# A change to a kernel

A Trainium2 kernel in raw Bass. Each change is traced through the code before it is run; then its result is given, and at the end why.

## The inputs

The reference program's inputs, by name, type and shape:

~~~text
x: float32 [2, 512, 1024]
ctx_4096: float32 [2, 1024, 1024]
L0_attn_attn_qkvw: float32 [1024, 3072]
L0_attn_attn_qkvb: float32 [3072]
L0_attn_attn_ow: float32 [1024, 1024]
L0_attn_attn_ob: float32 [1024]
L0_xattn_x1_scale: float32 [1]
L0_xattn_x1_zp: float32 [1]
L0_xattn_x2_scale: float32 [1]
L0_xattn_x2_zp: float32 [1]
L0_ffn_W_base: float32 [1024, 1024]
L0_ffn_b_base: float32 [1024]
L0_ffn_W_router: float32 [8, 1024]
L0_ffn_A: float32 [8, 16, 1024]
L0_ffn_B: float32 [8, 1024, 16]
~~~

## The kernel

This version passes the check below. Parts that the changes do not touch are left out, as marked.

~~~python
import concourse.bass as bass
from concourse import mybir
from concourse.alu_op_type import AluOpType as ALU
from contextlib import ExitStack
def decoder_layer(nc, xT, x, wqkv, qkvb, ow, ob, ctx_in, scales, wbT, bb, art, bt, out):
    f32, f32r, bf16, f16, u32 = mybir.dt.float32, mybir.dt.float32r, mybir.dt.bfloat16, mybir.dt.float16, mybir.dt.uint32
    ACT = mybir.ActivationFunctionType
    AX = mybir.AxisListType.X
    P = 128
    H = x.shape[1]
    TOK = x.shape[0]
    NB = ctx_in.shape[0]
    S = TOK // NB
    KT = H // P
    HD = 32
    HPG = P // HD
    G = H // P
    QT = S // P
    NS = HPG * QT
    UNITS = G * NB
    SM_SCALE = float(HD) ** -0.5
    NE = 8
    ER = art.shape[2] - NE
    R = ER // NE
    SCALING = 32.0 / R
    EPS = 1e-5
    QMAX = 255.0
    MAGIC = 1.5 * 2.0 ** 23
    PACK_HI2, PACK_LO, SHIFT = HD, 2 * HD, 3 * HD
    NT = TOK // P
    PACK_INC = 6 * 16
    FIRST = KT - 1
    es = ExitStack()
    with es:
        KB = 1024
        base = 16512
        def at(name, off, shape, dt):
            return nc.alloc_sbuf_tensor_at(name, shape, dt, offset=base + int(off * KB))
# ... lines 39 to 48 left out
        qp = at("qp", 108, [P, 2, HPG, S], f32r)
        kp = at("kp", 124, [P, 2, HPG, S], f32r)
# ... lines 51 to 106 left out
        banks = [es.enter_context(nc.psum_tensor(f"bank{i}", [P, 512], f32)) for i in range(8)]
        PROJ0, PROJ1, ST0, CTX = 0, 1, 4, 6
        MAX = (2, 3, 7)
        LAST_ACT = 384
        def rows_bank(s):
            return CTX if isinstance(s, int) and s == UNITS else PROJ0
        def context_bank(u):
            return MAX[1] if isinstance(u, int) and u == UNITS - 2 else CTX
# ... lines 115 to 119 left out
        ctx_d = nc.dram_tensor("ctx_scratch", [H, TOK], f32).ap()
        c2_d = nc.dram_tensor("c2_scratch", [NB * KT, P, H], bf16).ap()
        x2_d = nc.dram_tensor("x2_scratch", [TOK, H], f32).ap()
        r_d = nc.dram_tensor("r_scratch", [NS, P], f32).ap()
# ... lines 124 to 128 left out
        names = """x_hi_ok x_lo_ok wq_hi wq_lo bias_in const_in w_in w_hi_ok w_split proj_done hi_ok lo_ok vT_ok vt_mm v_ok
        max_mm rowmax m_mm m_hi_ok m_ok shift_in st_mm exp_ok sum_ok pv_mm r_ok r_mm r_row_ok r_out r_in ctx_ok
        ctx_out const_ok idb_ok ctxq_in ctxq_1 ctxq_2 ctxq_ok c2_out ow_hi ow_lo wb_in const_w
        cs_mm corr_ok sc_ok
        cx_pool cx_hi_ok cx_lo_ok cx_split cx7_hi cx7_lo xr_ok a_half a_mm r1_half r1_ok st1 mv1 ve1 rstd1 nm1 x1_ok qp1 qp2 c1_ok tr_mm c1T_ok
        b_mm k1 kc_ok x1c_ok t_ok r2_ok st2 mv2 ve2 rstd2 nm2 x2_ok
        bt_in bt_hi_ok bt_ok art_in wb_hi wb_lo_even wb_lo_odd xt_mm xt_ok xthi_ok xtlo_ok h_mm rv1 rv2 rv3 re_ok
        rw1 weights comb_ok hw_ok hwt_mm hwthi_ok hwtlo_ok c_mm c_half xb_ok r3_ok st3 mv3 ve3 rstd3 nm3
        wv_hi o_ok o_first o_second r3_half passed plus_ok zero_sum ctx_added scale_q w_scaled""".split()
        sem = {n: es.enter_context(nc.semaphore(n)) for n in names}
        big_in = [[es.enter_context(nc.semaphore(f"big_in{b}_{k}")) for k in range(KT)] for b in range(NB)]
        c2_in = [es.enter_context(nc.semaphore(f"c2_in{b}")) for b in range(NB)]
        wv_in = es.enter_context(nc.semaphore("wv_in"))
        by_parity = {n: [es.enter_context(nc.semaphore(f"{n}_{q}")) for q in range(2)]
                     for n in ("a_in", "xr_in", "x2_in", "x2_out", "o_out")}
        packed = [es.enter_context(nc.semaphore(f"packed{j}")) for j in range(HPG)]
        block = es.enter_context(nc.Block())
        def steps_of(eng, step):
            step(0, 0, 0)
            step(1, 1, 0)
            step(2, 0, 1)
            step(3, 1, 1)
            with eng.Fori(2, G - 1) as g:
                step(2 * g, 0, g)
                step(2 * g + 1, 1, g)
            for s in range(UNITS - 2, UNITS + 2):
                step(s, s % 2, s // 2)
        def stages(s):
            if not isinstance(s, int):
                return True, True, True
            return s < UNITS, 1 <= s <= UNITS, s >= 2
        def divides(s):
            return not isinstance(s, int) or s >= 3
        def score_slot(n, second):
            return 6 + (34 * n + 14) // 15 if second else 2 + (38 * n + 14) // 15
        def transposed_slot(n, third):
            return 8 + (39 * n + 14) // 15 if third else 2 + 3 * n
        def raw_home(n):
            return n if n < 2 else 2 + n % 2
        def max_bank(s, n):
            return MAX[1 - n % 2] if isinstance(s, int) and s == UNITS else MAX[n % 3]
        def wait_alone(eng, semaphore, value):
            eng.wait_ge(semaphore, value)
            eng.sem_inc(sem["passed"], 1)
        def bank(i, lo=0, hi=512):
            return banks[i][:, lo:hi]
        @block.sync
        def _(sp):
            def load_x(b, k):
                sp.dma_start(big_raw[:, b, k], xT[k * P:(k + 1) * P, b * S:(b + 1) * S]).then_inc(big_in[b][k], 16)
# ... lines 179 to 189 left out
            def pack(s, par, j, which):
                rows = slice(j * HD, (j + 1) * HD)
                if which == "q":
                    parts = ((qp, 0, q_hi), (qp, PACK_HI2, q_lo), (qp, PACK_LO, q_hi))
                else:
                    parts = ((kp, 0, k_hi), (kp, PACK_HI2, k_hi), (kp, PACK_LO, k_lo))
                if not isinstance(s, int) or s >= 2:
                    sp.wait_ge(sem["st_mm"], NS * (s - 2) + QT * (j + 1))
                for dst, row, src in parts:
                    sp.dma_start(dst[row:row + HD, par, j, :].bitcast(f32), src[rows, :].bitcast(f32)).then_inc(packed[j], 16)
            def load_ow(h, projected):
                sp.wait_ge(sem["proj_done"], projected)
                for k in range(0, KT, KT // 2):
                    sp.dma_start(big_raw[:, h, k:k + KT // 2], ow_v[:, k:k + KT // 2, h * S:(h + 1) * S]).then_inc(big_in[h][k], 16)
            def load_c2(b):
                sp.wait_ge(sem["c2_out"], 16 * KT * (b + 1))
                sp.dma_start(c2[:, b], c2_d[b * KT:(b + 1) * KT].rearrange("k p n -> p k n")).then_inc(c2_in[b], 16)
            def load_tile(n):
                q, ks = n % 2, KT - 1 if n < NT // 2 else KT
                if 4 <= n < 6:
                    sp.wait_ge(sem["cx_lo_ok"], n - 1)
                elif n >= 6:
                    sp.wait_ge(sem["cx_split"], n - 5)
                sp.dma_start(cx_raw[raw_home(n)][:, 0:ks], ctx_v[:, 0:ks, n * P:(n + 1) * P]).then_inc(by_parity["a_in"][q], 16)
            def store_context(u, q, gu):
                wait_alone(sp, sem["ctx_ok"], u + 1)
                sp.dma_start(ctx_d[bass.ds(gu * P, P), q * S:(q + 1) * S], ctxs[:, :]).then_inc(sem["ctx_out"], 16)
            def store_recip(u):
                wait_alone(sp, sem["r_row_ok"], u + 1)
                if not isinstance(u, int) or u >= 1:
                    wait_alone(sp, sem["r_in"], 16 * HPG * u)
                sp.dma_start(r_d, r_row[:, :]).then_inc(sem["r_out"], 16)
            def spread_recip(u):
                wait_alone(sp, sem["r_out"], 16 * (u + 1))
                if not isinstance(u, int) or u >= 1:
                    wait_alone(sp, sem["ctx_ok"], u)
                for j in range(HPG):
                    sp.dma_start(r_all[j * HD:(j + 1) * HD, :], r_heads[j:j + 1, :].to_broadcast([HD, S])).then_inc(sem["r_in"], 16)
            def store_shift(s, par):
                sp.wait_ge(sem["m_ok"], s)
                for half in range(2):
                    sp.dma_start(qp[SHIFT + half:SHIFT + half + 1, 1 - par, :, :].rearrange("a j (t q) -> a (j t) q", q=P).bitcast(f32),
                                 m_row[:, half, :].bitcast(f32)).then_inc(sem["shift_in"], 16)
            def step(s, par, g):
                proj, maxima, finish = stages(s)
                if proj:
                    if not isinstance(s, int) or s >= 1:
                        wait_alone(sp, sem["ctxq_ok"], s)
                    sp.dma_start(c_raw[:, :], ctx_tiles[bass.ds(s, 1)].rearrange("a p n -> (a p) n")).then_inc(sem["ctxq_in"], 16)
                begin = isinstance(s, int) and s == 0
                def load_w():
                    if begin:
                        sp.wait_ge(sem["wq_lo"], KT)
                    wait_alone(sp, sem["w_split"], 3 * (g + 1) - 1 + FIRST)
                    sp.dma_start(w_raw[:].rearrange("p a k c -> p (a k c)"), wq_v[bass.ds(g + 1, 1)].rearrange("a p n -> (a p) n")).then_inc(sem["w_in"], 16)
                if proj and not begin and par == 0 and (not isinstance(s, int) or s < UNITS - 2):
                    load_w()
                if divides(s) and (not isinstance(s, int) or s < UNITS):
                    store_context(s - 3, 1 - par, g - 2 + par)
                if finish:
                    store_recip(s - 2)
                if proj:
                    wait_alone(sp, sem["lo_ok"], 2 * s + 1)
                    early = range(1 if begin else HPG if isinstance(s, int) and s < 2 else 2)
                    for j in early:
                        pack(s, par, j, "q")
                if isinstance(s, int) and s == UNITS - 1:
                    sp.wait_ge(sem["w_split"], 3 * G - 1 + FIRST)
# ... lines 258 to 296 left out
            def load_residual(n):
                q = n % 2
                if n >= 2:
                    sp.wait_ge(sem["r1_ok"], n - 1)
                sp.dma_start(xres[:, q, :], x[n * P:(n + 1) * P, :]).then_inc(by_parity["xr_in"][q], 16)
            def store_x2(n):
                sp.wait_ge(sem["x2_ok"], n + 1)
                sp.dma_start(x2_d[n * P:(n + 1) * P, :], qtmp[:, n % 2, :]).then_inc(by_parity["x2_out"][n % 2], 16)
            def load_x2(n, par):
                if not isinstance(n, int) or n >= 2:
                    sp.wait_ge(sem["xb_ok"], n - 1)
                    wait_alone(sp, sem["xt_mm"], n - 1)
                if isinstance(n, int):
                    sp.wait_ge(by_parity["x2_out"][par], 16 * (n // 2 + 1))
                sp.dma_start(x2s[:, par, :], x2_d[bass.ds(n * P, P), :]).then_inc(by_parity["x2_in"][par], 16)
            def store(n, par):
                wait_alone(sp, sem["o_ok"], n + 1)
                sp.dma_start(out[bass.ds(n * P, P), :], r3[:, par, :]).then_inc(by_parity["o_out"][par], 16)
# ... lines 315 to 321 left out
            load_c2(0)
            sp.wait_ge(sem["st_mm"], NS * (UNITS - 1))
            load_residual(0)
            store_shift(UNITS, 0)
# ... lines 326 to 377 left out
            for q in range(2):
                sp.wait_ge(by_parity["o_out"][q], 16 * NT // 2 + 16 * q)
        @block.tensor
        def _(pe):
            def split_mm(dst, lhs, rhs, k, last_k, first=None):
                for n, (a, b) in enumerate(((0, 0), (0, 1), (1, 0))):
                    mm = nc.tensor.matmul(dst, lhs[a], rhs[b], start=(k == 0 and n == 0) if first is None else False,
                                          stop=(k == last_k and n == 2))
                return mm
            FIRST_HALVES = ((0, 0), (1, 0), (0, 1), (1, 1))
            def out_group(n, h, k):
# ... lines 389 to 412 left out
                home = n if n < 2 else 2 + n % 2
                mm = split_mm(bank(out_banks[n][h]), (cx_hi[home][:, k, :], cx_lo[home][:, k, :]),
                              (big_hi[:, h, k], big_lo[:, h, k]), k, KT - 1)
                if k == KT - 1:
                    mm.then_inc(sem["a_mm" if h else "a_half"], 1)
            def step(s, par, g):
# ... lines 419 to 421 left out
                def transpose_v():
                    pe.wait_ge(sem["vT_ok"], s)
                    pe.wait_ge(sem["lo_ok"], 2 * s)
                    if not isinstance(s, int) or s >= 2:
                        pe.wait_ge(sem["m_ok"], s - 1)
                        pe.wait_ge(sem["r_row_ok"], s - 1)
                    if isinstance(s, int) and s == 1:
                        pe.wait_ge(sem["const_ok"], 1)
                    for t in range(QT):
                        mm = nc.tensor.transpose(bank(PROJ0, t * P, (t + 1) * P), vT[:, t * P:(t + 1) * P], ident[:, :])
                    mm.then_inc(sem["vt_mm"], 1)
                def project(n):
                    piece, k = n // KT, n % KT
                    dst = bank(ST0 if (first or second) and piece == 2 else PROJ1 if piece != 1 else PROJ0)
                    if first:
                        if piece == 0:
# ... lines 438 to 460 left out
                def score(n):
                    j, t = n // QT, n % QT
                    if t == 0:
                        pe.wait_ge(packed[j], PACK_INC * s)
                    if n >= 2 and isinstance(s, int) and s == UNITS:
                        pe.wait_ge(sem["sum_ok"], NS * (s - 1) + n - 1)
                    elif n >= 3:
                        pe.wait_ge(sem["sum_ok"], NS * (s - 1) + n - 2)
                    elif n == 0 and (not isinstance(s, int) or s >= 2):
                        pe.wait_ge(sem["sum_ok"], NS * (s - 1))
                    nc.tensor.matmul(bank(max_bank(s, n)), qp[0:SHIFT, 1 - par, j, t * P:(t + 1) * P],
                                     kp[0:SHIFT, 1 - par, j, :], start=True, stop=True).then_inc(sem["max_mm"], 1)
                def columns_to_rows():
                    pe.wait_ge(sem["lo_ok"], 2 * s + 2)
                    pe.wait_ge(sem["rowmax"], NS * s)
                    wait_alone(pe, sem["r_ok"], s)
                    nc.tensor.transpose(banks[PROJ0][0:3 * NS, 0:P], columns[:, :], ident[:, :]).then_inc(sem["m_mm"], 1)
                def maxima_to_rows():
                    pe.wait_ge(sem["rowmax"], NS * s)
                    pe.wait_ge(sem["r_row_ok"], s - 1)
                    nc.tensor.transpose(banks[rows_bank(s)][0:NS, 0:P], m_col, ident[:, :]).then_inc(sem["m_mm"], 1)
                def recip_to_rows():
                    pe.wait_ge(sem["r_ok"], s - 1)
                    pe.wait_ge(sem["m_ok"], s - 1)
                    nc.tensor.transpose(banks[CTX][0:NS, P:2 * P], r_col, ident[:, :]).then_inc(sem["r_mm"], 1)
                def score_t(n):
                    j, t = n // QT, n % QT
                    if n == 0:
                        pe.wait_ge(sem["shift_in"], 32 * (s - 1))
                        if isinstance(s, int) and s == 2:
                            pe.wait_ge(sem["plus_ok"], 1)
                            pe.wait_ge(sem["vT_ok"], 2)
                    if n >= 2:
                        pe.wait_ge(sem["exp_ok"], NS * (s - 2) + n - 1)
                    nc.tensor.matmul(bank(ST0 + n % 2), kp[0:SHIFT + 2, par, j, t * P:(t + 1) * P],
                                     qp[0:SHIFT + 2, par, j, :], start=True, stop=True).then_inc(sem["st_mm"], 1)
                def context():
                    pe.wait_ge(sem["v_ok"], s - 1)
                    pe.wait_ge(sem["r_row_ok"], s - 1)
                    if isinstance(s, int) and s == UNITS:
                        pe.wait_ge(sem["sum_ok"], NS * s - 1)
                    elif proj and divides(s):
                        pe.wait_ge(sem["ctx_ok"], s - 2)
                    for t in range(QT):
                        pe.wait_ge(sem["exp_ok"], NS * (s - 1) - QT + t + 1)
                        for j in range(HPG):
                            mm = nc.tensor.matmul(banks[context_bank(s - 2)][j * HD:(j + 1) * HD, :], v_nat[:, par, t, j * HD:(j + 1) * HD],
                                                  probs[:, j, t, :], start=(t == 0), stop=(t == QT - 1), skip_group_check=True)
                    mm.then_inc(sem["pv_mm"], 1)
                def scores_and_first_tiles():
                    groups = [(n, h, k) for n, h in FIRST_HALVES[0:3] for k in range(KT - 1)]
                    done = 0
                    for n in range(NS):
                        score(n)
                        score_t(n)
                        while NS * done < len(groups) * (n + 1):
                            out_group(*groups[done])
                            done += 1
                    maxima_to_rows()
                    context()
                def last_scores_and_first_tiles():
                    groups = [FIRST_HALVES[3] + (k,) for k in range(KT - 1)] + [(n, h, KT - 1) for n in range(2) for h in range(2)]
                    for done in range(2):
                        out_group(*groups[done])
                    recip_to_rows()
                    done = 2
                    for n in range(NS):
                        score_t(n)
                        while NS * done < len(groups) * (n + 2) and done < len(groups):
                            out_group(*groups[done])
                            done += 1
                    context()
# ... lines 533 to 565 left out
            def out_project(n, h):
                for k in range(KT):
                    out_group(n, h, k)
            def column_sums(b):
                pe.wait_ge(sem["ctx_added"], UNITS // NB * (b + 1))
                if b == 0:
                    pe.wait_ge(sem["ctx_ok"], UNITS)
                else:
                    pe.wait_ge(sem["r1_ok"], 5)
                for h in range(2):
                    mm = nc.tensor.matmul(bank(sum_banks[b][h]), ones16[:, :], c_sum[:, b, h * 512:(h + 1) * 512], start=True, stop=True)
                mm.then_inc(sem["cs_mm"], 1)
            def transpose_c1(m):
                pe.wait_ge(sem["c1_ok"], m + 1)
                if m == 0:
                    pe.wait_ge(sem["r1_half"], 3)
                else:
                    pe.wait_ge(sem["c1T_ok"], m)
                c1p = banks[c1_bank][:, :].bitcast(bf16)
                for k in range(KT):
                    mm = nc.tensor.transpose(c1p[:, k * P:(k + 1) * P], c1[:, k * P:(k + 1) * P], identb[:, :])
                mm.then_inc(sem["tr_mm"], 1)
            def context_product(m):
# ... lines 589 to 597 left out
                for h in range(2):
                    for k in range(KT):
                        mm = nc.tensor.matmul(bank(product_banks[h]), c1T[:, m % 2, k, :], c2[:, m // (NT // 2), k, h * 512:(h + 1) * 512],
                                              start=(k == 0), stop=(k == KT - 1))
                mm.then_inc(sem["b_mm"], 1)
            def transpose_x2(n, par, i):
# ... lines 604 to 612 left out
                for k in range(KT):
                    mm = nc.tensor.transpose(bank(into[k // 4], (k % 4) * P, (k % 4 + 1) * P), x2s[:, par, k * P:(k + 1) * P], ident[:, :])
                mm.then_inc(sem["xt_mm"], 1)
            def hidden(n):
                pe.wait_ge(sem["xt_ok"], n + 1)
                if isinstance(n, int) and n == 0:
                    pe.wait_ge(sem["art_in"], 16)
                else:
                    pe.wait_ge(sem["hw_ok"], n)
                for k in range(KT):
                    mm = nc.tensor.matmul(banks[hidden_bank][:, 0:ER + NE], x2T[:, k, :], art_sb[:, k, :], start=(k == 0), stop=(k == KT - 1))
                mm.then_inc(sem["h_mm"], 1)
            def base(n, par, h):
                if h == 0:
                    pe.wait_ge(sem["xtlo_ok"], n + 1)
                    if not isinstance(n, int) or n >= 2:
                        pe.wait_ge(sem["r3_ok"], n - 1)
                    elif n == 1:
                        pe.wait_ge(sem["r1_ok"], NT)
                for k in range(KT):
                    if isinstance(n, int) and n == 0:
                        pe.wait_ge(sem["wb_lo_odd" if k % 2 else "wb_lo_even"], h * KT // 2 + k // 2 + 1)
                    split_mm(bank(base_banks[par][h]), (x2T_hi[par][:, k, :], x2T_lo[par][:, k, :]),
                             (wb_hi[h][:, k], wb_lo[h][:, k]), k, -1)
            def last_quarters(n, par):
                for q in range(2):
                    dst = banks[x2_banks[q]][:, 0:256]
                    cols = slice(q * 256, (q + 1) * 256)
                    bt_cols = slice(512 + q * 256, 768 + q * 256)
                    for k in range(KT):
                        if q == 0 and k == 4:
                            experts(n, par, (0,))
                        split_mm(dst, (x2T_hi[par][:, k, :], x2T_lo[par][:, k, :]),
                                 (wb_hi[1][:, k, cols], wb_lo[1][:, k, cols]), k, -1)
                    mm = split_mm(dst, (hwT_hi[:, :], hwT_lo[:, :]), (bt_hi[:, bt_cols], bt_lo[:, bt_cols]), 0, 0, first=False)
                    mm.then_inc(sem["c_mm" if q else "c_half"], 1)
            def transpose_hw(n):
                pe.wait_ge(sem["hw_ok"], n + 1)
                if not isinstance(n, int) or n >= 1:
                    pe.wait_ge(sem["hwtlo_ok"], n)
                    if isinstance(n, int) and n == 1:
                        pe.wait_ge(sem["c1T_ok"], NT)
                else:
                    pe.wait_ge(sem["c1T_ok"], NT - 1)
                nc.tensor.transpose(banks[hw_bank][:, 0:P], hw[:, :], ident[:, :]).then_inc(sem["hwt_mm"], 1)
            def experts(n, par, halves=(0, 1)):
                pe.wait_ge(sem["hwtlo_ok"], n + 1)
                if isinstance(n, int) and n == 0:
                    pe.wait_ge(sem["bt_ok"], 1)
                for h in halves:
                    cols = slice(h * 512, (h + 1) * 512)
                    mm = split_mm(bank(base_banks[par][h]), (hwT_hi[:, :], hwT_lo[:, :]), (bt_hi[:, cols], bt_lo[:, cols]), 0, 0, first=False)
                mm.then_inc(sem["c_mm" if h else "c_half"], 1)
# ... lines 666 to 721 left out
        def _(act):
            def split_x(b, ks):
                for k in ks:
                    act.wait_ge(big_in[b][k], 32 - 16 * b)
                    nc.scalar.activation(big_hi[:, b, k], big_raw[:, b, k], ACT.Identity).then_inc(sem["x_hi_ok"], 1)
# ... lines 727 to 731 left out
            def step(s, par, g):
                proj, maxima, finish = stages(s)
                prev = not isinstance(s, int) or s >= 1
                def exp_scores(i):
                    j, t = i // QT, i % QT
                    act.wait_ge(sem["st_mm"], NS * (s - 2) + i + 1)
                    if i == 0 and (not isinstance(s, int) or s >= 3):
                        act.wait_ge(sem["pv_mm"], s - 2)
                    nc.scalar.activation(probs[:, j, t, :], bank(ST0 + i % 2), ACT.Exp).then_inc(sem["exp_ok"], 1)
                def exp_sum(n):
                    act.wait_ge(sem["rowmax"], NS * (s - 1) + n + 1)
                    nc.scalar.activation(bank(max_bank(s, n)), bank(max_bank(s, n)), ACT.Exp, bias=m_col[:, n:n + 1],
                                         accum_out=l_col[:, 1 - par, n:n + 1]).then_inc(sem["sum_ok"], 1)
# ... lines 745 to 754 left out
                def pack_first_keys(j):
                    rows = slice(j * HD, (j + 1) * HD)
                    for row, src in ((0, k_hi), (PACK_HI2, k_hi), (PACK_LO, k_lo)):
                        act.dma_start(kp[row:row + HD, 0, j, :].bitcast(f32), src[rows, :].bitcast(f32)).then_inc(packed[j], 16)
                if not prev:
                    act.wait_ge(sem["lo_ok"], 2)
# ... lines 761 to 781 left out
            def split_cx(n):
                q = n % 2
                act.wait_ge(by_parity["a_in"][q], 16 * (n // 2 + 1))
                act.wait_ge(sem["a_mm"], n - 1)
                nc.scalar.activation(cx_hi[2 + q][:].rearrange("p k c -> p (k c)"), cx_raw[raw_home(n)][:].rearrange("p k c -> p (k c)"), ACT.Identity).then_inc(sem["cx_hi_ok"], 1)
            def normalise_x1(n):
                act.wait_ge(sem["nm1"], n + 1)
                nc.scalar.activation(x1s[n % 4][:, :], x1s[n % 4][:, :], ACT.Identity, scale=mv[:, 3 * (n % 2), 2:3], bias=mv[:, 3 * (n % 2), 3:4]).then_inc(sem["x1_ok"], 1)
                act.wait_ge(sem["x1_ok"], n + 1)
                if n >= 1:
                    act.wait_ge(sem["c1_ok"], n)
                else:
                    act.wait_ge(sem["pv_mm"], UNITS)
                nc.scalar.activation(quant[:, :], x1s[n % 4][:, :], ACT.Relu, scale=sc[:, 4:5], bias=sc[:, 1:2]).then_inc(sem["qp1"], 1)
            def centre_c1(n):
                act.wait_ge(sem["qp2"], n + 1)
                if n == 0:
                    act.wait_ge(sem["ctx_out"], 16 * (UNITS - 1))
                else:
                    act.wait_ge(sem["tr_mm"], n)
                if n >= 2:
                    act.wait_ge(sem["k1"], n - 1)
                nc.scalar.activation(c1[:, :], quant[:, :], ACT.Identity, bias=consts[:, 3:4], accum_out=c1_sum[:, n % 2:n % 2 + 1]).then_inc(sem["c1_ok"], 1)
            def copy_c1T(m):
                act.wait_ge(sem["tr_mm"], m + 1)
                if m >= 2:
                    act.wait_ge(sem["b_mm"], m - 1)
                nc.scalar.activation(c1T[:, m % 2].rearrange("p k c -> p (k c)"), banks[c1_bank][:, :].bitcast(bf16), ACT.Copy).then_inc(sem["c1T_ok"], 1)
            def scale_product(m):
                act.wait_ge(sem["b_mm"], m + 1)
                act.wait_ge(sem["kc_ok"], m + 1)
                if m >= 2:
                    act.wait_ge(by_parity["x2_out"][m % 2], 16 * (m // 2))
                for h in range(2):
                    last = nc.scalar.activation(qtmp[:, m % 2, h * 512:(h + 1) * 512], bank(product_banks[h]), ACT.Identity,
                                                scale=sc[:, 5:6], bias=kcol[:, 1:2])
                last.then_inc(sem["t_ok"], 1)
            def normalise_x2(m):
                act.wait_ge(sem["nm2"], m + 1)
                nc.scalar.activation(qtmp[:, m % 2, :], x1s[m % 4][:, :], ACT.Identity, scale=mv[:, 1 + m % 2, 2:3], bias=mv[:, 1 + m % 2, 3:4]).then_inc(sem["x2_ok"], 1)
            def round_wb(h, k):
                act.wait_ge(sem["wb_in"], 16 * (KT + 2 * h))
                if h == 0:
                    act.wait_ge(sem["b_mm"], NT // 2)
                else:
                    act.wait_ge(sem["a_mm"], NT)
                nc.scalar.activation(wb_hi[h][:, k], wb_raw[h][:, k], ACT.Identity).then_inc(sem["wb_hi"], 1)
            def copy_x2T(n, into=x2_banks):
                act.wait_ge(sem["xt_mm"], n + 1)
                if not isinstance(n, int) or n >= 1:
                    act.wait_ge(sem["h_mm"], n)
                    act.wait_ge(sem["xtlo_ok"], n)
                for h in range(2):
                    mm = nc.scalar.activation(x2T[:, 4 * h:4 * h + 4, :].rearrange("p k c -> p (k c)"), bank(into[h]), ACT.Copy)
                mm.then_inc(sem["xt_ok"], 1)
            def exp_logits(n):
                act.wait_ge(sem["rv3"], n + 1)
                nc.scalar.activation(rt[:, 8:16], rt[:, 0:8], ACT.Exp, bias=rt[:, 16:17]).then_inc(sem["re_ok"], 1)
            def normalise_out(n, par):
                act.wait_ge(sem["nm3"], n + 1)
                nc.scalar.activation(r3[:, par, :], r3[:, par, :], ACT.Identity, scale=mv[:, 0, 2:3], bias=mv[:, 0, 3:4]).then_inc(sem["o_ok"], 1)
# ... lines 843 to 904 left out
            def last_step(n, par, more):
                exp_logits(n)
                if more:
                    copy_x2T(n + 1)
                    normalise_out(n, par)
                    return
                act.wait_ge(sem["nm3"], n + 1)
                nc.scalar.activation(r3[:, par, 0:LAST_ACT], r3[:, par, 0:LAST_ACT], ACT.Identity, scale=mv[:, 0, 2:3], bias=mv[:, 0, 3:4]).then_inc(sem["o_first"], 1)
            last_step(3, 1, True)
            for i in range(2, NT // 2 - 1):
                last_step(2 * i, 0, True)
                last_step(2 * i + 1, 1, True)
            last_step(NT - 2, 0, True)
            last_step(NT - 1, 1, False)
        @block.gpsimd
        def _(pool):
            def split_w(g_next, piece, done):
                pool.wait_ge(sem["w_in"], 16 * g_next)
                wait_alone(pool, sem["proj_done"], done)
                if piece == 0:
                    nc.gpsimd.tensor_scalar(w_raw[:, 0], w_raw[:, 0], SM_SCALE, 0.0, ALU.mult, ALU.add).then_inc(sem["w_scaled"], 1)
                    wait_alone(pool, sem["w_scaled"], g_next)
                nc.gpsimd.tensor_scalar(w_hi[:, piece], w_raw[:, piece], 1.0, 0.0, ALU.mult, ALU.add).then_inc(sem["w_hi_ok"], 1)
                pool.wait_ge(sem["w_hi_ok"], 3 * g_next + piece + FIRST - 1)
                nc.gpsimd.tensor_tensor(w_lo[:, piece], w_raw[:, piece], w_hi[:, piece].bitcast(f32), ALU.subtract).then_inc(sem["w_split"], 1)
            def split_first_wk(k):
                pool.wait_ge(big_in[0][k], 32)
                nc.gpsimd.tensor_scalar(w_hi[:, 1, k], w_raw[:, 1, k], 1.0, 0.0, ALU.mult, ALU.add).then_inc(sem["w_hi_ok"], 1)
                pool.wait_ge(sem["w_hi_ok"], k + 1)
                nc.gpsimd.tensor_tensor(w_lo[:, 1, k], w_raw[:, 1, k], w_hi[:, 1, k].bitcast(f32), ALU.subtract).then_inc(sem["w_split"], 1)
            nc.gpsimd.memset(ident[:, :], 0.0).then_inc(sem["idb_ok"], 1)
            nc.gpsimd.memset(ones16[:, :], 1.0).then_inc(sem["idb_ok"], 1)
            nc.gpsimd.memset(columns[:, :], 0.0).then_inc(sem["idb_ok"], 1)
            nc.gpsimd.memset(consts[:, 0:1], -0.5).then_inc(sem["idb_ok"], 1)
            nc.gpsimd.iota(iota[:, :], [[1, NE]], channel_multiplier=0, allow_small_or_imprecise_dtypes=True).then_inc(sem["idb_ok"], 1)
            pool.wait_ge(sem["idb_ok"], 5)
            nc.gpsimd.affine_select(out=ident[:, :], in_=ident[:, :], compare_op=ALU.not_equal, fill=1.0,
                                    base=0, pattern=[[-1, P]], channel_multiplier=1).then_inc(sem["idb_ok"], 1)
            pool.wait_ge(sem["idb_ok"], 6)
            nc.gpsimd.tensor_copy(identb[:, :], ident[:, :]).then_inc(sem["const_ok"], 1)
            for k in range(KT):
                split_first_wk(k)
            pool.wait_ge(sem["wv_hi"], 1)
            nc.gpsimd.tensor_tensor(w_lo[:, 2], w_raw[:, 2], w_hi[:, 2].bitcast(f32), ALU.subtract).then_inc(sem["w_split"], 1)
            pool.wait_ge(sem["w_split"], FIRST + 2)
            nc.gpsimd.memset(kp[SHIFT:SHIFT + 2, :, :, :].bitcast(f32), 1.0).then_inc(sem["plus_ok"], 1)
            pool.wait_ge(sem["plus_ok"], 1)
            nc.gpsimd.memset(c_sum[:, :, :], 0.0).then_inc(sem["zero_sum"], 1)
            pool.wait_ge(sem["zero_sum"], 1)
            def add_context(s, b):
                wait_alone(pool, sem["ctxq_ok"], s + 1)
                if not isinstance(s, int) or s >= 1:
                    wait_alone(pool, sem["ctx_added"], s)
                nc.gpsimd.tensor_tensor(c_sum[:, b], c_sum[:, b], c_q[:, :], ALU.add).then_inc(sem["ctx_added"], 1)
            def split_ow(h, k):
                pool.wait_ge(big_in[h][k // 4 * 4], 48 - 16 * h)
                nc.gpsimd.tensor_scalar(big_hi[:, h, k], big_raw[:, h, k], 1.0, 0.0, ALU.mult, ALU.add).then_inc(sem["ow_hi"], 1)
                pool.wait_ge(sem["ow_hi"], h * KT + k + 1)
                nc.gpsimd.tensor_tensor(big_lo[:, h, k], big_raw[:, h, k], big_hi[:, h, k].bitcast(f32), ALU.subtract).then_inc(sem["ow_lo"], 1)
            def step(s, par, g, b):
                proj, maxima, finish = stages(s)
                split = proj and par == 1 and (not isinstance(s, int) or s < UNITS - 1)
                second = isinstance(s, int) and s == 1
                if second:
                    split_w(g + 1, 0, 3 * s + 1)
                if proj:
                    if isinstance(s, int) and s == UNITS - 1:
                        for k in range(KT // 2):
                            split_ow(0, k)
                    wait_alone(pool, sem["ctxq_in"], 16 * (s + 1))
                    if isinstance(s, int) and s == 0:
                        pool.wait_ge(sem["sc_ok"], 3)
                    nc.gpsimd.tensor_scalar(c_raw[:, :], c_raw[:, :], sc[:, 6:7], sc[:, 3:4], ALU.mult, ALU.add).then_inc(sem["ctxq_1"], 1)
                if split:
                    if not second:
                        split_w(g + 1, 0, 3 * s + 1)
                    split_w(g + 1, 1, 3 * s + 2)
                    if not second:
                        add_context(s, b)
                    split_w(g + 1, 2, 3 * s + 3)
                if proj and (second or not split) and not (isinstance(s, int) and s == UNITS - 1):
                    add_context(s, b)
            def split_tile(n):
                home, q, ks = n if n < 2 else 2 + n % 2, n % 2, slice(0, KT - 1)
                pool.wait_ge(by_parity["a_in"][q], 16 * (n // 2 + 1))
                if n == 0:
                    pool.wait_ge(sem["ctxq_ok"], UNITS)
                elif n == 1:
                    pool.wait_ge(sem["proj_done"], 3 * UNITS)
                elif n == 2:
                    pool.wait_ge(sem["pv_mm"], UNITS - 1)
                else:
                    pool.wait_ge(sem["st_mm"], NS * UNITS)
                nc.gpsimd.tensor_scalar(cx_hi[home][:, ks], cx_raw[raw_home(n)][:, ks], 1.0, 0.0, ALU.mult, ALU.add).then_inc(sem["cx_pool"], 1)
                pool.wait_ge(sem["cx_pool"], n + 1)
                nc.gpsimd.tensor_tensor(cx_lo[home][:, ks], cx_raw[raw_home(n)][:, ks], cx_hi[home][:, ks].bitcast(f32), ALU.subtract).then_inc(sem["cx_lo_ok"], 1)
            step(0, 0, 0, 0)
            step(1, 1, 0, 0)
            step(2, 0, 1, 0)
            step(3, 1, 1, 0)
            for b in range(NB):
                with pool.Fori(2 + b * (G // NB - 2), G // NB + b * (G // NB - 1)) as g:
                    step(2 * g, 0, g, b)
                    step(2 * g + 1, 1, g, b)
            step(UNITS - 2, 0, G - 1, 1)
            step(UNITS - 1, 1, G - 1, 1)
            for k in range(KT // 2, KT):
                split_ow(0, k)
            add_context(UNITS - 1, 1)
            split_tile(0)
# ... lines 1015 to 1018 left out
            def residual(n):
                if n == 0:
                    pool.wait_ge(sem["const_w"], 16)
                pool.wait_ge(by_parity["xr_in"][n % 2], 16 * (n // 2 + 1))
                nc.gpsimd.tensor_tensor(xres[:, n % 2, :], xres[:, n % 2, :], ob_sb[:, :], ALU.add).then_inc(sem["xr_ok"], 1)
            def rstd(ve, ok, n, row):
                pool.wait_ge(sem[ve], n)
                nc.gpsimd.tensor_tensor(mv[:, row, 2:3], mv[:, row, 1:2], consts[:, 0:1], ALU.pow).then_inc(sem[ok], 1)
            def add_correction(m):
                pool.wait_ge(sem["corr_ok"], m // (NT // 2) + 1)
                pool.wait_ge(sem["qp1"], m + 1)
                nc.gpsimd.tensor_tensor(x1s[m % 4][:, :], x1s[m % 4][:, :], corr[:, m // (NT // 2), :], ALU.add).then_inc(sem["x1c_ok"], 1)
            def split_wb(h, k):
                pool.wait_ge(sem["wb_hi"], h * KT + k + 1)
                nc.gpsimd.tensor_tensor(wb_lo[h][:, k], wb_raw[h][:, k], wb_hi[h][:, k].bitcast(f32), ALU.subtract).then_inc(sem["wb_lo_odd"], 1)
            def add_bias(n, par, i):
                pool.wait_ge(by_parity["x2_in"][par], 16 * (i + 1))
                if not isinstance(n, int) or n >= 2:
                    pool.wait_ge(sem["r3_ok"], n - 1)
                elif n == 1:
                    pool.wait_ge(sem["x1c_ok"], NT)
                nc.gpsimd.tensor_tensor(xb[:, par, :], x2s[:, par, :], bb_sb[:, :], ALU.add).then_inc(sem["xb_ok"], 1)
            def rstd1(n):
                rstd("ve1", "rstd1", n + 1, 3 * (n % 2))
            def rstd2(m):
                rstd("ve2", "rstd2", m + 1, 1 + m % 2)
# ... lines 1045 to 1100 left out
        def _(dve):
            def split_wq(k):
                dve.wait_ge(big_in[0][k], 32)
                nc.vector.tensor_scalar(w_hi[:, 0, k], w_raw[:, 0, k], SM_SCALE, None, ALU.mult).then_inc(sem["wq_hi"], 1)
                dve.wait_ge(sem["wq_hi"], k + 1)
                nc.vector.scalar_tensor_tensor(w_lo[:, 0, k], w_raw[:, 0, k], SM_SCALE, w_hi[:, 0, k].bitcast(f32),
                                               ALU.mult, ALU.subtract).then_inc(sem["wq_lo"], 1)
            def split_x(b, ks):
                for k in ks:
                    if b == 0:
                        split_wq(k)
                    dve.wait_ge(sem["x_hi_ok"], b * KT + k + 1)
                    nc.vector.tensor_tensor(big_lo[:, b, k], big_raw[:, b, k], big_hi[:, b, k].bitcast(f32), ALU.subtract).then_inc(sem["x_lo_ok"], 1)
# ... lines 1114 to 1121 left out
                nc.vector.tensor_scalar(sc[:, 8:9], sc[:, 3:4], 0.0, QMAX, ALU.max, ALU.min).then_inc(sem["sc_ok"], 1)
                dve.wait_ge(sem["sc_ok"], 1)
                nc.vector.tensor_scalar(sc[:, 7:9], sc[:, 7:9], MAGIC, -MAGIC, ALU.add, ALU.add).then_inc(sem["sc_ok"], 1)
                dve.wait_ge(sem["sc_ok"], 2)
                nc.vector.tensor_tensor(sc[:, 9:10], sc[:, 7:8], sc[:, 1:2], ALU.subtract)
                nc.vector.tensor_tensor(sc[:, 10:11], sc[:, 8:9], sc[:, 3:4], ALU.subtract).then_inc(sem["sc_ok"], 1)
                dve.wait_ge(sem["sc_ok"], 3)
                for n in range(2):
                    last = nc.vector.tensor_scalar(consts[:, 1 + n:2 + n], sc[:, 7 + n:8 + n], MAGIC, None, ALU.add)
                last.then_inc(sem["sc_ok"], 1)
                dve.wait_ge(sem["sc_ok"], 4)
            def divide(u):
                dve.wait_ge(sem["r_in"], 16 * HPG * (u + 1))
                dve.wait_ge(sem["pv_mm"], u + 1)
                if isinstance(u, int) and u >= UNITS - 1:
                    dve.wait_ge(sem["ctx_out"], 16 * (u - 1))
                elif not isinstance(u, int) or u >= 1:
                    dve.wait_ge(sem["ctx_out"], 16 * u)
                nc.vector.tensor_tensor(ctxs[:, :], bank(context_bank(u)), r_all[:, :], ALU.mult).then_inc(sem["ctx_ok"], 1)
            def invert_sums(u, q):
                dve.wait_ge(sem["sum_ok"], NS * (u + 1))
                if not isinstance(u, int) or u >= 1:
                    dve.wait_ge(sem["m_mm"], u)
                nc.vector.reciprocal(r_col, l_col[:, q]).then_inc(sem["r_ok"], 1)
            def copy_recip(u):
                last = isinstance(u, int) and u == UNITS - 1
                if last:
                    dve.wait_ge(sem["r_mm"], 1)
                else:
                    dve.wait_ge(sem["m_mm"], u + 1)
                if not isinstance(u, int) or u >= 1:
                    dve.wait_ge(sem["r_out"], 16 * u)
                source = banks[CTX][0:NS, P:2 * P] if last else banks[PROJ0][2 * NS:3 * NS, 0:P]
                nc.vector.tensor_copy(r_row[:, :], source).then_inc(sem["r_row_ok"], 1)
            def step(s, par, g):
                proj, maxima, finish = stages(s)
                begin = isinstance(s, int) and s == 0
                def low(piece):
                    hi, lo = ((q_hi, q_lo), (k_hi, k_lo))[piece]
                    wait_alone(dve, sem["proj_done"], 3 * s + piece + 1)
                    if not isinstance(s, int) or s >= 1:
                        for h in range(HPG):
                            wait_alone(dve, packed[h], PACK_INC * s)
                    nc.vector.tensor_scalar(hi[:, :], bank(PROJ1 if piece == 0 else PROJ0),
                                            bias[:, bass.ds(g, 1), piece:piece + 1].rearrange("p a b -> p (a b)"), None, ALU.add).then_inc(sem["hi_ok"], 1)
                    wait_alone(dve, sem["hi_ok"], 2 * s + piece + 1)
                    nc.vector.scalar_tensor_tensor(lo[:, :], bank(PROJ1 if piece == 0 else PROJ0),
                                                   bias[:, bass.ds(g, 1), piece:piece + 1].rearrange("p a b -> p (a b)"),
                                                   hi[:, :].bitcast(f32), ALU.add, ALU.subtract).then_inc(sem["lo_ok"], 1)
                def clip_context(s):
                    dve.wait_ge(sem["ctxq_1"], s + 1)
                    if not isinstance(s, int) or s >= 1:
                        dve.wait_ge(sem["c2_out"], 16 * s)
                    nc.vector.tensor_scalar(c_raw[:, :], c_raw[:, :], 0.0, QMAX, ALU.max, ALU.min).then_inc(sem["ctxq_2"], 1)
                def round_context(s):
                    dve.wait_ge(sem["ctxq_2"], s + 1)
                    if not isinstance(s, int) or s >= 1:
                        dve.wait_ge(sem["ctx_added"], s)
                    nc.vector.tensor_scalar(c_q[:, :], c_raw[:, :], MAGIC, consts[:, 2:3], ALU.add, ALU.subtract).then_inc(sem["ctxq_ok"], 1)
                second = isinstance(s, int) and s == 1
                def copy_v():
                    dve.wait_ge(sem["vt_mm"], s)
                    if not isinstance(s, int) or s >= 3:
                        dve.wait_ge(sem["pv_mm"], s - 2)
                    nc.vector.tensor_copy(v_nat[:, 1 - par].rearrange("p t c -> p (t c)"), bank(PROJ0)).then_inc(sem["v_ok"], 1)
                early = isinstance(s, int) and 1 <= s <= 2
                if maxima and not early:
# ... lines 1189 to 1191 left out
                for n in range(NS):
                    if maxima:
                        dve.wait_ge(sem["max_mm"], NS * (s - 1) + n + 1)
                        if n == 0 and (not isinstance(s, int) or s >= 2):
                            dve.wait_ge(sem["m_mm"], s - 1)
                        nc.vector.reduce_max(m_col[:, n:n + 1], bank(max_bank(s, n)), AX, negate=True).then_inc(sem["rowmax"], 1)
                    if early and n == 2:
                        copy_v()
# ... lines 1200 to 1237 left out
            def column_correction(b):
                dve.wait_ge(sem["cs_mm"], b + 1)
                for h in range(2):
                    last = nc.vector.tensor_scalar(corr[:, b, h * 512:(h + 1) * 512], bank(sum_banks[b][h]), sc[:, 9:10], sc[:, 5:6], ALU.mult, ALU.mult)
                last.then_inc(sem["corr_ok"], 1)
            def split_last_group(n):
                home, cols = n if n < 2 else 2 + n % 2, slice(n * P, (n + 1) * P)
                if n == 3:
                    dve.wait_ge(sem["st_mm"], NS * UNITS)
                nc.vector.tensor_copy(cx_hi[home][:, KT - 1, :], ctxs[:, cols]).then_inc(sem["cx7_hi"], 1)
                dve.wait_ge(sem["cx7_hi"], n + 1)
                nc.vector.tensor_tensor(cx_lo[home][:, KT - 1, :], ctxs[:, cols], cx_hi[home][:, KT - 1, :].bitcast(f32), ALU.subtract).then_inc(sem["cx7_lo"], 1)
# ... lines 1250 to 1256 left out
            nc.vector.tensor_scalar(sc[:, 11:12], sc[:, 9:10], sc[:, 10:11], float(H), ALU.mult, ALU.mult).then_inc(sem["sc_ok"], 1)
            nc.vector.tensor_scalar(consts[:, 3:4], consts[:, 1:2], -1.0, None, ALU.mult).then_inc(sem["sc_ok"], 1)
            def split_cx(n):
                q = n % 2
                dve.wait_ge(sem["cx_hi_ok"], n + 1 - NT // 2)
                nc.vector.tensor_tensor(cx_lo[2 + q][:, :], cx_raw[2 + q][:, :], cx_hi[2 + q][:, :].bitcast(f32), ALU.subtract).then_inc(sem["cx_split"], 1)
            def stats(r, row, n, a, b, c):
                for h in range(2):
                    last = nc.vector.bn_stats(st[:, min(row, 1), h, :], r[:, h * 512:(h + 1) * 512])
                last.then_inc(sem[a], 1)
                aggregate(row, n, a, b, c)
            def aggregate(row, n, a, b, c):
                wait_alone(dve, sem[a], n)
                nc.vector.bn_aggr(mv[:, row, 0:2], st[:, min(row, 1)].rearrange("p a b -> p (a b)")).then_inc(sem[b], 1)
                dve.wait_ge(sem[b], n)
                nc.vector.tensor_scalar(mv[:, row, 1:2], mv[:, row, 1:2], EPS, None, ALU.add).then_inc(sem[c], 1)
            def minus_mean(row, n, ok, done):
                dve.wait_ge(sem[ok], n)
                nc.vector.tensor_scalar(mv[:, row, 3:4], mv[:, row, 0:1], mv[:, row, 2:3], -1.0, ALU.mult, ALU.mult).then_inc(sem[done], 1)
            def residual_sum(n):
# ... lines 1277 to 1281 left out
                for h in range(2):
                    cols = slice(h * 512, (h + 1) * 512)
                    dve.wait_ge(sem["a_mm" if h else "a_half"], n + 1)
                    nc.vector.tensor_tensor(x1s[n % 4][:, cols], bank(out_banks[n][h]), xres[:, n % 2, cols], ALU.add).then_inc(sem["r1_ok" if h else "r1_half"], 1)
                dve.wait_ge(sem["r1_ok"], n + 1)
                dve.wait_ge(sem["r1_half"], n + 1)
                stats(x1s[n % 4], 3 * (n % 2), n + 1, "st1", "mv1", "ve1")
            def quantise(n):
                dve.wait_ge(sem["qp1"], n + 1)
                nc.vector.tensor_scalar(quant[:, :], quant[:, :], QMAX, MAGIC, ALU.min, ALU.add).then_inc(sem["qp2"], 1)
            def row_correction(m):
                dve.wait_ge(sem["c1_ok"], m + 1)
                if m >= 1:
                    dve.wait_ge(sem["t_ok"], m)
                nc.vector.tensor_scalar(kcol[:, 0:1], c1_sum[:, m % 2:m % 2 + 1], sc[:, 10:11], sc[:, 11:12], ALU.mult, ALU.add).then_inc(sem["k1"], 1)
                dve.wait_ge(sem["k1"], m + 1)
                nc.vector.tensor_scalar(kcol[:, 1:2], kcol[:, 0:1], sc[:, 5:6], None, ALU.mult).then_inc(sem["kc_ok"], 1)
            def add_product(m):
                dve.wait_ge(sem["t_ok"], m + 1)
                dve.wait_ge(sem["x1c_ok"], m + 1)
                nc.vector.tensor_tensor(x1s[m % 4][:, :], x1s[m % 4][:, :], qtmp[:, m % 2, :], ALU.add).then_inc(sem["r2_ok"], 1)
            def product_stats(m):
                dve.wait_ge(sem["r2_ok"], m + 1)
                if m >= 2:
                    dve.wait_ge(sem["x2_ok"], m - 1)
                stats(x1s[m % 4], 1 + m % 2, m + 1, "st2", "mv2", "ve2")
            def split_wb(h, k):
                dve.wait_ge(sem["wb_hi"], h * KT + k + 1)
                nc.vector.tensor_tensor(wb_lo[h][:, k], wb_raw[h][:, k], wb_hi[h][:, k].bitcast(f32), ALU.subtract).then_inc(sem["wb_lo_even"], 1)
            def split_x2T(n, par):
                dve.wait_ge(sem["xt_ok"], n + 1)
                if not isinstance(n, int) or n >= 2:
                    dve.wait_ge(sem["c_mm"], n - 1)
                nc.vector.tensor_copy(x2T_hi[par][:].rearrange("p k c -> p (k c)"), x2T[:].rearrange("p k c -> p (k c)")).then_inc(sem["xthi_ok"], 1)
                dve.wait_ge(sem["xthi_ok"], n + 1)
                nc.vector.tensor_tensor(x2T_lo[par][:, :, :], x2T[:, :, :], x2T_hi[par][:, :, :].bitcast(f32), ALU.subtract).then_inc(sem["xtlo_ok"], 1)
# ... lines 1318 to 1345 left out
            def split_hw(n):
                dve.wait_ge(sem["hwt_mm"], n + 1)
                if not isinstance(n, int) or n >= 1:
                    dve.wait_ge(sem["c_mm"], n)
                nc.vector.tensor_copy(hwT_hi[:, :], banks[hw_bank][:, 0:P]).then_inc(sem["hwthi_ok"], 1)
                dve.wait_ge(sem["hwthi_ok"], n + 1)
                nc.vector.tensor_tensor(hwT_lo[:, :], banks[hw_bank][:, 0:P], hwT_hi[:, :].bitcast(f32), ALU.subtract).then_inc(sem["hwtlo_ok"], 1)
            def first_mean(n):
                minus_mean(3 * (n % 2), n + 1, "rstd1", "nm1")
            def second_mean(m):
                minus_mean(1 + m % 2, m + 1, "rstd2", "nm2")
# ... lines 1357 to 1361 left out
            dve.wait_ge(sem["sc_ok"], 6)
# ... lines 1363 to 1447 left out
            def output_mean(n):
                minus_mean(0, n + 1, "rstd3", "nm3")
# ... lines 1450 to 1501 left out
def kernel(x, ctx_4096, L0_attn_attn_qkvw, L0_attn_attn_qkvb, L0_attn_attn_ow, L0_attn_attn_ob,
# ... lines 1503 to 1507 left out
    P = 128
    B, S, H = x.shape
    G = H // P
# ... lines 1511 to 1524 left out
    E, R, _ = L0_ffn_A.shape
# ... lines 1526 to 1529 left out
    aps = [nc.dram_tensor(f"in_{n}", a.shape, mybir.dt.from_np(a.dtype), kind="ExternalInput").ap() for n, a in arrays.items()]
    out = nc.dram_tensor("out", (B * S, H), mybir.dt.float32, kind="ExternalOutput").ap()
# ... lines 1532 to 1535 left out
~~~

## The check

Each version is built for the chip and then run in the instruction-level simulator with its race detector on. The run must end, and the outputs must be finite and agree with the reference within bounds. A version can fail by a data race, a semaphore race, a deadlock, NaN or inf, wrong values, a read of memory that it has not written, or a refusal by the build. The simulator fills memory that was never written with NaN and refuses most reads of bytes that still belong to an earlier tile.

## Change 1, to the kernel above

~~~diff
--- before.py
+++ after.py
@@ -227,6 +227,8 @@
                     sp.dma_start(r_all[j * HD:(j + 1) * HD, :], r_heads[j:j + 1, :].to_broadcast([HD, S])).then_inc(sem["r_in"], 16)
             def store_shift(s, par):
                 sp.wait_ge(sem["m_ok"], s)
+                if isinstance(s, int) and s == 1:
+                    sp.wait_ge(sem["plus_ok"], 3)
                 for half in range(2):
                     sp.dma_start(qp[SHIFT + half:SHIFT + half + 1, 1 - par, :, :].rearrange("a j (t q) -> a (j t) q", q=P).bitcast(f32),
                                  m_row[:, half, :].bitcast(f32)).then_inc(sem["shift_in"], 16)
@@ -488,12 +490,12 @@
                     if n == 0:
                         pe.wait_ge(sem["shift_in"], 32 * (s - 1))
                         if isinstance(s, int) and s == 2:
-                            pe.wait_ge(sem["plus_ok"], 1)
+                            pe.wait_ge(sem["plus_ok"], 3)
                             pe.wait_ge(sem["vT_ok"], 2)
                     if n >= 2:
                         pe.wait_ge(sem["exp_ok"], NS * (s - 2) + n - 1)
-                    nc.tensor.matmul(bank(ST0 + n % 2), kp[0:SHIFT + 2, par, j, t * P:(t + 1) * P],
-                                     qp[0:SHIFT + 2, par, j, :], start=True, stop=True).then_inc(sem["st_mm"], 1)
+                    nc.tensor.matmul(bank(ST0 + n % 2), kp[:, par, j, t * P:(t + 1) * P],
+                                     qp[:, par, j, :], start=True, stop=True).then_inc(sem["st_mm"], 1)
                 def context():
                     pe.wait_ge(sem["v_ok"], s - 1)
                     pe.wait_ge(sem["r_row_ok"], s - 1)
@@ -947,7 +949,7 @@
             pool.wait_ge(sem["wv_hi"], 1)
             nc.gpsimd.tensor_tensor(w_lo[:, 2], w_raw[:, 2], w_hi[:, 2].bitcast(f32), ALU.subtract).then_inc(sem["w_split"], 1)
             pool.wait_ge(sem["w_split"], FIRST + 2)
-            nc.gpsimd.memset(kp[SHIFT:SHIFT + 2, :, :, :].bitcast(f32), 1.0).then_inc(sem["plus_ok"], 1)
+            nc.gpsimd.memset(kp[SHIFT:P, :, :, :].bitcast(f32), 0.0).then_inc(sem["plus_ok"], 1)
             pool.wait_ge(sem["plus_ok"], 1)
             nc.gpsimd.memset(c_sum[:, :, :], 0.0).then_inc(sem["zero_sum"], 1)
             pool.wait_ge(sem["zero_sum"], 1)
@@ -975,6 +977,10 @@
                     if isinstance(s, int) and s == 0:
                         pool.wait_ge(sem["sc_ok"], 3)
                     nc.gpsimd.tensor_scalar(c_raw[:, :], c_raw[:, :], sc[:, 6:7], sc[:, 3:4], ALU.mult, ALU.add).then_inc(sem["ctxq_1"], 1)
+                    if isinstance(s, int) and s == 0:
+                        pool.wait_ge(sem["ctxq_1"], 1)
+                        nc.gpsimd.memset(kp[SHIFT:SHIFT + 2, :, :, :].bitcast(f32), 1.0).then_inc(sem["plus_ok"], 1)
+                        pool.wait_ge(sem["plus_ok"], 2)
                 if split:
                     if not second:
                         split_w(g + 1, 0, 3 * s + 1)
@@ -984,6 +990,10 @@
                     split_w(g + 1, 2, 3 * s + 3)
                 if proj and (second or not split) and not (isinstance(s, int) and s == UNITS - 1):
                     add_context(s, b)
+                if isinstance(s, int) and s == 0:
+                    pool.wait_ge(sem["ctx_added"], 1)
+                    nc.gpsimd.memset(qp[SHIFT:P, :, :, :].bitcast(f32), 0.0).then_inc(sem["plus_ok"], 1)
+                    pool.wait_ge(sem["plus_ok"], 3)
             def split_tile(n):
                 home, q, ks = n if n < 2 else 2 + n % 2, n % 2, slice(0, KT - 1)
                 pool.wait_ge(by_parity["a_in"][q], 16 * (n // 2 + 1))
~~~

### Trace

1. Hunks in order.
 - `store_shift`: SP waits `plus_ok` 3 when s is the int 1, before its two DMAs into `qp` rows 96 and 97.
 - `score_t`: PE waits `plus_ok` 3 instead of 1 at s == 2. Both operands widen from rows 0:98 to all 128 rows of `kp` and `qp`. The banks (ST0, ST0+1) and `st_mm` are unchanged.
 - Pool preamble: the memset of `kp` rows 96:98 to 1.0 becomes a memset of rows 96:128 to 0.0. It still makes `plus_ok` 1.
 - Pool step 0, after the `c_raw` scale: wait `ctxq_1` 1, memset `kp` rows 96:98 to 1.0, `plus_ok` to 2, wait 2.
 - Pool step 0, at the end: wait `ctx_added` 1, memset `qp` rows 96:128 to 0.0, `plus_ok` to 3, wait 3.

2. Shapes. HD = 32, P = 128, HPG = 4, SHIFT = 96. The code uses 512-wide banks and `S` columns per head; S = 512 fits one bank, so QT = 4 and NS = 16. `qp` and `kp` at 108 and 124 KB span 2*4*512*4 = 16384 bytes each, so `qp` ends exactly where `kp` starts. No allocation changes, so no space sum moves.

3. Legality. The new memsets start at partition 96 and cover 32 or 2 partitions in SBUF on Pool. The old line already started at 96 with the same `bitcast(f32)`. Pool writes SBUF only here. The matmul now contracts over 128 rows from partition 0, the full array height, and its moving side is 512 columns into one 2 KiB bank. The Trainium skill gives a 128 by 512 moving operand as the maximum, so it fits.

4. Are all rows that `score_t` now reads written? It reads `kp[:, par, j, ...]` and `qp[:, par, j, :]`.
 - Rows 0:96 come from `pack`, and for the first keys from `pack_first_keys`, at offsets 0, 32 and 64, each 32 rows.
 - Rows 96:98 of `kp` come from the ones memset.
 - Rows 98:128 of `kp` come from the zero memset.
 - Rows 96:98 of `qp` come from `store_shift`.
 - Rows 98:128 of `qp` come from the new zero memset.
 The memsets use `:, :, :`, so both parities and all four heads are covered. No NaN remains in the widened range.

5. Values. The added 30 rows contribute 0.0 * 0.0 = 0 to each sum. Rows 96 and 97 contribute 1.0 times each shift part, as before, provided the ones and shifts land after the zeros.

6. Do the ones land after the zeros in `kp`? The zero memset increments `plus_ok` to 1 and the next line is `pool.wait_ge(sem["plus_ok"], 1)`. The ones memset comes much later on the same queue, so the completion wait stands between them. The Trainium skill warns that Pool program order does not by itself order different Q7 cores; this wait supplies what is needed.

7. Can a shift land before the `qp` zero memset and be erased? The first shift is step 1's, into parity 1 - 1 = 0. Its call in the SP step is in left-out lines, but the function itself waits `plus_ok` 3 when s == 1. The unrolled part passes int 1. Step 2's shift goes to parity 1, without its own wait, yet it is issued by the same SP queue after that wait has passed. Later steps likewise. The third increment fires on completion of the `qp` memset, so every shift follows it.

8. Could PE read early? The first `score_t` is at s == 2. It waits `shift_in` 32 and `plus_ok` 3. The third increment follows Pool's waits for 1 and 2, so it covers all three memsets. Later steps follow on the same PE queue. The `score` matmul reads rows 0:96 only, disjoint from the memsets.

9. Does the semaphore stay unambiguous? In the printed lines only Pool increments `plus_ok`, once each at three places, and it waits after every one. Values 1, 2 and 3 are each met by one increment. Any unseen wait for 1 would still be met.

10. Is there a deadlock at SP's new wait? `plus_ok` 3 needs `ctx_added` 1. Pool step 0 has par 0, so `split` is false and `add_context(0, 0)` runs. It waits `ctxq_ok` 1. DVE supplies that through `clip_context(0)` and `round_context(0)`, needing `ctxq_1` 1, which Pool raises before the new ones memset. SP's own step 1 begins with `wait_alone(sp, sem["ctxq_ok"], 1)`, so if its shift store sits in step 1 that link is already satisfied. Pool's remaining inputs are `ctxq_in` 16, from SP step 0's first DMA, and `sc_ok` 3, from DVE's constants. None needs a shift. The new Pool waits are on its own preceding instructions, including `ctxq_1` 1 and `ctx_added` 1. Pool step 1's `split_w` is only delayed by the memsets. No cycle appears.

11. Could the memsets race with packing? `pack(0, 0, j, "q")` on SP and `pack_first_keys` on ACT may run at the same time as them, on rows 0:96. The memsets hold rows 96:128. Disjoint partitions, so no shared bytes.

12. Might another tensor share those bytes? The layout lines 39 to 48 and 51 to 106 are left out.
 - For `kp`, the previous memset already wrote rows 96:98 over the full free range at the same point, so a full-partition occupant would already have been hit; only one confined to rows 98:127 would be new.
 - For `qp`, parity 0 is packed in step 0; parity 1 is first packed in step 1, while the memset writes parity 1 rows at the end of Pool step 0. An early occupant of parity 1 is not visible in print.
 - At the tail, `load_residual(0)` waits `st_mm` NS*(UNITS-1). A reuse of a retired parity behind `st_mm` still waits for the widened matmul, since `st_mm` is incremented by it.

13. Weighing. Initialization, order, semaphore values and the arithmetic all close on printed lines. The riskiest new access is the `qp` zero memset against the first shift DMA; `sp.wait_ge(sem["plus_ok"], 3)` closes it. The residual doubt is an unseen early alias of `qp` parity 1. The forecast is that the version passes.

Verdict before the run: it passes the check (chance of passing: 88 in 100).

### Result

The version passed the check. It also gave the right result on a Trainium2 chip.

## Why change 1 passed

A near version failed with a data race:

~~~text
RaceCondition: Serialization hazard (Pool instruction with Q7 core 6 writing SBUF partitions 96-111 then Pool instruction with Q7 core 0 writing SBUF partitions 96-111): the earlier instruction is Pool instruction #32 and engine Pool is only synchronized with Pool instructions through #31 when the current instruction issues; two Q7 cores both reading, or both writing, the same 16 SBUF partitions at the same time can corrupt data and hang the Pool engine (seen on trn2 hardware). Make the Pool engine wait for the earlier instruction's completion before it issues the current one.
Earlier instruction:
[cut]
~~~

From that version to this one:

~~~diff
--- before.py
+++ after.py
@@ -979,5 +979,7 @@
                     nc.gpsimd.tensor_scalar(c_raw[:, :], c_raw[:, :], sc[:, 6:7], sc[:, 3:4], ALU.mult, ALU.add).then_inc(sem["ctxq_1"], 1)
                     if isinstance(s, int) and s == 0:
+                        pool.wait_ge(sem["ctxq_1"], 1)
                         nc.gpsimd.memset(kp[SHIFT:SHIFT + 2, :, :, :].bitcast(f32), 1.0).then_inc(sem["plus_ok"], 1)
+                        pool.wait_ge(sem["plus_ok"], 2)
                 if split:
                     if not second:
@@ -990,6 +992,7 @@
                     add_context(s, b)
                 if isinstance(s, int) and s == 0:
-                    pool.wait_ge(sem["plus_ok"], 2)
+                    pool.wait_ge(sem["ctx_added"], 1)
                     nc.gpsimd.memset(qp[SHIFT:P, :, :, :].bitcast(f32), 0.0).then_inc(sem["plus_ok"], 1)
+                    pool.wait_ge(sem["plus_ok"], 3)
             def split_tile(n):
                 home, q, ks = n if n < 2 else 2 + n % 2, n % 2, slice(0, KT - 1)
~~~

The easiest place to break is Pool's step 0. The chip rule comes from the message: two Q7 cores writing the same 16 partitions at once can corrupt data and hang Pool. A memset that starts at partition 96 has core 0 on 96-111, while an instruction that starts at 0 has core 6 there. Alternating the two kinds without a completion wait overlaps the cores, even though the buffers differ.

The near version issued the `kp` ones memset straight after the `c_raw` `tensor_scalar`, and the `qp` memset after `add_context` with a wait only on `plus_ok` 2. Its message, core 6 then core 0 writing 96-111, fits either pair. The first is likely the one reported, since it is issued first. The message does not name the pair.

This version closes each switch. `pool.wait_ge(sem["ctxq_1"], 1)` precedes the ones memset, and `plus_ok` 2 precedes `add_context`. `pool.wait_ge(sem["ctx_added"], 1)` precedes the `qp` memset, and `plus_ok` 3 precedes step 1's `split_w`. In the preamble, `w_split` `FIRST + 2` and `plus_ok` 1 surround the `kp` zero memset as they did before, and these stand in the passing kernel too.

The zeros make rows 98:128 add 0, and `store_shift` waits for `plus_ok` 3, so the shifts follow the zeros.

The trace in hindsight. The forecast was right. Steps 4 to 8 rightly close initialization, values and the order against the shift DMAs and PE.

The Q7 hazard was only half reached. Step 6 cites core order for zeros and ones, both of which start at 96, so their cores map alike. Step 10 treats the `ctxq_1` and `ctx_added` waits only as possible deadlocks, and step 13 names the `qp` memset against the shift DMA as riskiest. The switch between starts 0 and 96 was not tested.

Steps 7, 10 and 12 rest partly on left-out lines: the first shift's call, the call order in DVE's step, and possible aliases of `qp` and `kp`. The passing check and the chip run show no fault from these.

To carry over. When adding a Pool memset that starts at a partition other than 0 among full-height Pool instructions, check for a completion wait on both sides of it, even if the buffers are unrelated.
